# A change to a kernel

A Trainium2 kernel in Tile for eight cores. Each change is traced through the code before it is run; then its result is given, and at the end why.

## The inputs

From the reference program:

~~~python
kernel_name = 'mk_adj_resnorm_d4_adj_64_a9a1d7'
~~~

The reference program's inputs, by name, type and shape, before any split over the cores:

~~~text
x: bfloat16 [8, 2048, 64]
adj: bfloat16 [2048, 2048]
L0_gnn_embedding: bfloat16 [2048, 16]
L0_gnn_weight: bfloat16 [16, 3, 64, 64]
L0_gnn_bias: bfloat16 [16, 64]
L1_gnn_net_params: bfloat16 [8192]
L2_gnn_weight_self: bfloat16 [64, 64]
L2_gnn_weight_neighbor: bfloat16 [64, 64]
L2_gnn_bias: bfloat16 [64]
L3_gnn_weight: bfloat16 [320, 64]
L3_gnn_bias: bfloat16 [64]
~~~

## The kernel

This version passes the check below.

~~~python
import concourse.bass as bass
import concourse.tile as tile
from concourse import mybir
BF = mybir.dt.bfloat16
F32 = mybir.dt.float32
ALU = mybir.AluOpType
ACT = mybir.ActivationFunctionType
BL = (4, 4, 4, 2, 1, 1)
ET = mybir.EngineType
EPS = 1e-5
def input_shard_spec():
    return {"x": (("core_a", "core_b", "hbm"), None, None)}
def kernel(tc, ins, outs):
    nc = tc.nc
    x, adj = ins["x"], ins["adj"]
    emb, w0, b0 = ins["L0_gnn_embedding"], ins["L0_gnn_weight"], ins["L0_gnn_bias"]
    w1 = ins["L1_gnn_net_params"]
    w2s, w2n, b2 = ins["L2_gnn_weight_self"], ins["L2_gnn_weight_neighbor"], ins["L2_gnn_bias"]
    w3, b3 = ins["L3_gnn_weight"], ins["L3_gnn_bias"]
    out = outs[0]
    def bc(ap, axis, n):
        shape = list(ap.shape)
        shape.insert(axis, n)
        return ap.unsqueeze(axis).to_broadcast(shape)
    with tc.tile_pool(name="const", bufs=1) as cp, \
         tc.tile_pool(name="data", bufs=1) as dp, \
         tc.tile_pool(name="work", bufs=3) as wp, \
         tc.tile_pool(name="small", bufs=4) as sp, \
         tc.tile_pool(name="psum", bufs=1, space=bass.MemoryType.PSUM) as pp:
        def mm(o, lhsT, rhs, start):
            nc.tensor.matmul(o, lhsT, rhs, start=start, stop=True, skip_group_check=True)
        def v64(ps):
            return ps.rearrange("p (t f) -> p t f", f=64)
        def big(name):
            return pp.tile([128, 512], F32, tag="big", bufs=4, name=name)
        def wk(name, dt=F32, n=512):
            return pp.tile([128, n], dt, tag="wk", bufs=4, name=name)
        comb = cp.tile([128, 16, 128], BF, name="comb")
        W = cp.tile([128, 8, 3, 64], BF, name="W")
        Rc = cp.tile([128, 64], BF, name="Rc")
        bt = cp.tile([128, 64], BF, name="bt")
        AT = cp.tile([128, 16, 2048], BF, name="AT")
        w0v = w0.rearrange("(j h) k i o -> h k i j o", h=2)
        def loadW(k):
            for h in range(2):
                nc.sync.dma_start(W[h * 64:(h + 1) * 64, :, k, :], w0v[h][k])
        def loadA(k):
            r = slice(b0s[k] * 128, (b0s[k] + BL[k]) * 128)
            nc.sync.dma_start_transpose(AT[:, :, r], adj[r, :])
        b0s = [sum(BL[:k]) for k in range(len(BL))]
        nc.sync.dma_start(comb[:, :, 64:80], emb.rearrange("(t p) d -> p t d", p=128))
        nc.sync.dma_start(comb[:, :, 0:64], x[0].rearrange("(t p) f -> p t f", p=128))
        loadW(0)
        loadW(2)
        nc.sync.dma_start(bt[64:80, :], b0[:, :])
        loadA(0)
        loadW(1)
        for k in range(1, len(BL)):
            loadA(k)
        BD = cp.tile([128, 7, 128], BF, name="BD")
        raw = cp.tile([128, 7, 64], BF, name="raw")
        w1v = w1.rearrange("(l f g) -> f l g", l=2, f=64)
        w3v = w3.rearrange("(k i) o -> i k o", k=5)
        braw = cp.tile([128, 2, 64], BF, name="braw")
        nc.gpsimd.memset(comb[:, :, 80:128], 0.0)
        ident = cp.tile([128, 128], BF, name="ident")
        nc.vector.memset(ident[:], 0.0)
        Sel = cp.tile([128, 8, 2, 64], BF, name="Sel")
        nc.vector.memset(Sel[:], 0.0)
        SelX = cp.tile([128, 2, 64], BF, name="SelX")
        nc.vector.memset(SelX[:], 0.0)
        nc.gpsimd.affine_select(out=ident[:], in_=ident[:], compare_op=ALU.not_equal, fill=1.0,
                                base=0, pattern=[[-1, 128]], channel_multiplier=1)
        nc.gpsimd.affine_select(out=SelX[:], in_=SelX[:], compare_op=ALU.not_equal, fill=1.0, base=0,
                                pattern=[[0, 2], [-1, 64]], channel_multiplier=1)
        nc.gpsimd.affine_select(out=Sel[:], in_=Sel[:], compare_op=ALU.not_equal, fill=1.0, base=-64,
                                pattern=[[-2, 8], [-1, 2], [0, 64]], channel_multiplier=1)
        nc.vector.memset(BD[:], 0.0)
        for h in range(2):
            s = slice(h * 64, (h + 1) * 64)
            nc.sync.dma_start(BD[s, 0:2, s], w1v)
            nc.sync.dma_start(raw[s, 0, :], w2n[:, :])
            nc.sync.dma_start(raw[s, 1, :], w2s[:, :])
            nc.sync.dma_start(raw[s, 2:7, :], w3v)
        nc.sync.dma_start(braw[0:1, 0, :], b2[None, :])
        nc.sync.dma_start(braw[0:1, 1, :], b3[None, :])
        def centre(eng, dst, src, S, axis, n):
            eng.scalar_tensor_tensor(dst, bc(S, axis, 64), -1.0 / 64, src, ALU.mult, ALU.add)
        Wx = cp.tile([128, 8, 64], BF, name="Wx")
        Wm = cp.tile([128, 8, 64], BF, name="Wm")
        Wa = cp.tile([128, 8, 64], BF, name="Wa")
        Wd = wp.tile([128, 8, 64], F32, tag="Wd", bufs=1, name="Wd")
        Sw = cp.tile([128, 3, 8], F32, name="Sw")
        Sb = cp.tile([128, 1], F32, name="Sb")
        AX = mybir.AxisListType.X
        def prepRc():
            nc.vector.memset(Rc[:], 0.0)
            nc.vector.tensor_scalar(Rc[0:64, :], ident[0:64, 0:64], -1.0 / 64, None, ALU.add)
            nc.vector.tensor_reduce(Sb[64:80, :], bt[64:80, :], AX, ALU.add)
            nc.vector.scalar_tensor_tensor(Rc[64:80, :], Sb[64:80, :].to_broadcast([16, 64]), -1.0 / 64,
                                           bt[64:80, :], ALU.mult, ALU.add)
        def prepWx():
            nc.vector.tensor_tensor(Wd[:], W[:, :, 0, :], W[:, :, 2, :], ALU.subtract)
            nc.vector.tensor_reduce(Sw[:, 0, :], Wd[:], AX, ALU.add)
            centre(nc.vector, Wx[:], Wd[:], Sw[:, 0, :], 2, 8)
        def prepW(k, dst):
            nc.vector.tensor_reduce(Sw[:, k, :], W[:, :, k, :], AX, ALU.add)
            centre(nc.vector, dst[:], W[:, :, k, :], Sw[:, k, :], 2, 8)
        pre = cp.tile([128, 5, 64], F32, name="pre")
        Sp = cp.tile([128, 5], F32, name="Sp")
        Sr = cp.tile([128, 2], F32, name="Sr")
        brow = cp.tile([128, 2, 4, 64], BF, name="brow")
        ones = cp.tile([128, 128], BF, name="ones")
        eps = cp.tile([128, 1], F32, name="eps")
        nc.vector.memset(eps[:], EPS)
        def prepRest():
            eng = nc.gpsimd
            for h in range(2):
                s = slice(h * 64, (h + 1) * 64)
                eng.tensor_copy(pre[s, 0, :], raw[s, 0, :])
                eng.tensor_tensor(pre[s, 1, :], raw[s, 1, :], ident[s, s], ALU.add)
                eng.tensor_tensor(pre[s, 3, :], raw[s, 3, :], raw[s, 5, :], ALU.add)
                eng.tensor_tensor(pre[s, 4, :], raw[s, 4, :], raw[s, 6, :], ALU.add)
                eng.tensor_tensor(pre[s, 2, :], raw[s, 2, :], pre[s, 4, :], ALU.subtract)
                eng.tensor_tensor(pre[s, 2, :], pre[s, 2, :], ident[s, s], ALU.add)
                eng.tensor_tensor(pre[s, 4, :], pre[s, 4, :], pre[s, 4, :], ALU.add)
            eng.memset(brow[:], 0.0)
            eng.memset(ones[:], 0.0)
            eng.memset(ones[0:1, :], 1.0)
            nc.vector.tensor_reduce(Sp[:], pre[:], AX, ALU.add)
            nc.vector.tensor_reduce(Sr[0:1, :], braw[0:1], AX, ALU.add)
            for h in range(2):
                s = slice(h * 64, (h + 1) * 64)
                centre(nc.vector, BD[s, 2:7, s], pre[s], Sp[s], 2, 5)
            for k in range(2):
                nc.vector.scalar_tensor_tensor(brow[0:1, k], bc(Sr[0:1, k:k + 1].to_broadcast([1, 64]), 1, 4),
                                               -1.0 / 64, bc(braw[0:1, k], 1, 4), ALU.mult, ALU.add)
        E = cp.tile([128, 8, 2048], BF, name="E")
        xT2 = cp.tile([128, 2048], BF, name="xT2")
        rT = cp.tile([128, 2048], BF, name="rT")
        Ax = dp.tile([128, 16, 2, 64], BF, name="Ax")
        x1 = dp.tile([128, 16, 64], BF, name="x1")
        x2 = dp.tile([128, 16, 64], BF, name="x2")
        x3 = dp.tile([128, 16, 128], BF, name="x3")
        z = dp.tile([128, 16, 64], BF, name="z")
        u = [dp.tile([128, 16, 64], BF, name="u%d" % i) for i in range(4)]
        r3 = z
        xo = dp.tile([128, 4, 256], BF, name="xo")
        xT_2 = dp.tile([128, 16, 128], BF, name="xT_2")
        xT_3 = dp.tile([128, 2048], BF, name="xT_3")
        nc.gpsimd.memset(x3[:, :, 64:128], 0.0)
        ev = E[:, 0:4, :].rearrange("p a b -> p (a b)").rearrange("p (r q) -> p r q", r=8)
        def flat(ap):
            return ap.rearrange("p a b -> p (a b)")
        def ln_stats(ps):
            ss = sp.tile([128, 4], F32, tag="ss", name="ss")
            rs = sp.tile([128, 4], F32, tag="rs", name="rs")
            for t in range(4):
                jk = sp.tile([128, 64], BF, tag="jk", name="jk")
                nc.scalar.activation(jk[:], ps[:, t, :], ACT.Square, scale=0.125,
                                     accum_out=ss[:, t:t + 1])
            return ss, rs
        def ln_apply(ps, dst, st):
            ss, rs = st
            nc.scalar.activation(ss[:], ss[:], ACT.Sqrt, bias=eps[:])
            nc.vector.reciprocal(rs[:], ss[:])
            nc.vector.tensor_tensor(dst, ps, bc(rs[:], 2, 64), ALU.mult)
        def ln_full(y, dst):
            st = sp.tile([128, 4, 6], F32, tag="st", name="st")
            ag = sp.tile([128, 4, 2], F32, tag="ag", name="ag")
            rs = sp.tile([128, 4], F32, tag="rs", name="rs")
            for t in range(4):
                nc.vector.bn_stats(st[:, t, :], y[:, t, :])
            for t in range(4):
                nc.vector.bn_aggr(ag[:, t, :], st[:, t, :])
            nc.scalar.activation(rs[:], ag[:, :, 1], ACT.Sqrt, bias=eps[:])
            nc.vector.reciprocal(rs[:], rs[:])
            for t in range(4):
                nc.vector.tensor_scalar(dst[:, t, :], y[:, t, :], ag[:, t, 0:1], rs[:, t:t + 1],
                                        ALU.subtract, ALU.mult)
        def trblock(src, b, dstT):
            dv = wp.tile([128, 2, 128], BF, tag="xTb", name="xTb") if dstT is None else dstT[:, 2 * b:2 * b + 2, :]
            pt = wk("pt", BF, 256)
            for pr in range(2):
                t = b * 4 + pr * 2
                nc.tensor.transpose(pt[:, pr * 128:(pr + 1) * 128], flat(src[:, t:t + 2, :]), ident[:])
            nc.scalar.copy(dv[:, :, :], pt[:].rearrange("p (a q) -> p a q", q=128))
            return dv
        def projblock(dv, w, udst, b):
            pu = wk("pu")
            for pr in range(2):
                mm(pu[:, pr * 128:(pr + 1) * 128], dv[:, pr, :], BD[:, w, :], pr == 0)
            nc.scalar.copy(udst[:, b * 4:(b + 1) * 4, :], v64(pu[:, 0:256]))
        def dupT(src, n, name):
            pt = wk("pd")
            for t in range(n):
                mm(pt[:, t * 128:(t + 1) * 128], flat(src(t)), ident[:], t == 0)
            o = wp.tile([128, 512], BF, tag="dT", bufs=3, name=name)
            nc.scalar.copy(o[:, 0:n * 128], pt[:, 0:n * 128])
            return o[:, 0:n * 128]
        def newY():
            return wp.tile([128, 8, 512], BF, tag="Y", bufs=4, name="Y")
        def ymul(Y, src, T0, n, np=2):
            s = slice(T0 * 128, (T0 + n) * 128)
            q = slice((T0 % 4) * 128, (T0 % 4 + n) * 128)
            nv = 8 - np
            if np:
                nc.gpsimd.tensor_tensor(Y[:, nv:8, q], E[:, nv:8, s], bc(src, 1, np), ALU.mult)
            nc.vector.tensor_tensor(Y[:, 0:nv, q], E[:, 0:nv, s], bc(src, 1, nv), ALU.mult)
        out0 = []
        def o0(T):
            return out0[T // 8][:, (T % 8) * 64:(T % 8 + 1) * 64]
        def ymm(Y, T0, n, wt):
            for T in range(T0, T0 + n):
                for j in range(8):
                    mm(o0(T), Y[:, j, (T % 4) * 128:(T % 4 + 1) * 128], wt[:, j, :], False)
        def residual(g):
            for T in range(g * 4, g * 4 + 4):
                if T % 8 == 0:
                    out0.append(big("out0"))
                mm(o0(T), rT[:, T * 128:(T + 1) * 128], Rc[:], T % 8 == 0)
        def etr(g):
            pa = wk("pa", BF, 512)
            for t in range(4):
                nc.tensor.transpose(pa[:, t * 128:(t + 1) * 128], comb[:, g * 4 + t, :], ident[:])
            nc.scalar.copy(rT[:, g * 512:(g + 1) * 512], pa[:])
        def esel(g):
            gs = slice(g * 512, (g + 1) * 512)
            for i in (0, 1, 2, 3, -1, 4, 5, 6, 7):
                pb = wk("pe")
                mm(pb[:], flat(SelX[:]) if i < 0 else flat(Sel[:, i]), rT[:, gs], True)
                if i < 0:
                    nc.vector.tensor_copy(xT2[:, gs], pb[:])
                elif i in (2, 5):
                    nc.vector.tensor_copy(E[:, i, gs], pb[:])
                else:
                    nc.scalar.copy(E[:, i, gs], pb[:])
        def xmul(g):
            Y = newY()
            ymul(Y, xT2[:, g * 512:(g + 1) * 512], g * 4, 4)
            return Y
        def xmm(Y, g):
            residual(g)
            ymm(Y, g * 4, 4, Wx)
        def hop1(k):
            ph = wk("hop1")
            n = BL[k]
            for t in range(n):
                T = b0s[k] + t
                for m in range(16):
                    mm(ph[:, t * 64:(t + 1) * 64], AT[:, m, T * 128:(T + 1) * 128], comb[:, m, 0:64],
                       t == 0 and m == 0)
            nc.scalar.copy(Ax[:, b0s[k]:b0s[k] + n], bc(v64(ph[:, 0:n * 64]), 2, 2))
        def dup1(k, Y, np=2):
            d = dupT(lambda t: Ax[:, b0s[k] + t], BL[k], "AxT")
            ymul(Y, d, b0s[k], BL[k], np)
        hop2 = []
        def hop2pairs(k):
            lo, hi = b0s[k], b0s[k] + BL[k]
            for T in range(hi):
                hb = T // 8
                st = len(hop2) <= hb
                if st:
                    hop2.append(big("hop2"))
                for m in (range(lo, hi) if T < lo else range(hi)):
                    mm(hop2[hb][:, (T % 8) * 64:(T % 8 + 1) * 64], AT[:, m, T * 128:(T + 1) * 128],
                       Ax[:, m, 0, :], st)
                    st = False
        def dup2(g):
            AAx = wp.tile([128, 4, 2, 64], BF, tag="AAx", bufs=4, name="AAx")
            hv = v64(hop2[g // 2][:, (g % 2) * 256:(g % 2 + 1) * 256])
            nc.scalar.activation(AAx[:], bc(hv, 2, 2), ACT.Copy, scale=2.0)
            return AAx
        man = tc.manual_schedule(engines={ET.PE, ET.DVE, ET.Activation, ET.Pool})
        man.__enter__()
        prepRc()
        etr(0)
        etr(1)
        esel(0)
        prepWx()
        Yx = {0: xmul(0)}
        etr(2)
        esel(1)
        Yx[1] = xmul(1)
        xmm(Yx[0], 0)
        etr(3)
        esel(2)
        Yx[2] = xmul(2)
        xmm(Yx[1], 1)
        hop1(0)
        esel(3)
        Yx[3] = xmul(3)
        xmm(Yx[2], 2)
        hop2pairs(0)
        Y1 = {0: newY()}
        dup1(0, Y1[0])
        xmm(Yx[3], 3)
        prepW(1, Wm)
        hop1(1)
        ymm(Y1[0], 0, 4, Wm)
        Y1[1] = newY()
        dup1(1, Y1[1])
        hop2pairs(1)
        prepW(2, Wa)
        ymm(Y1[1], 4, 4, Wm)
        hop1(2)
        Y1[2] = newY()
        dup1(2, Y1[2])
        hop2pairs(2)
        hop1(3)
        Y1[3] = newY()
        dup1(3, Y1[3])
        hop2pairs(3)
        hop1(4)
        hop2pairs(4)
        hop1(5)
        hop2pairs(5)
        ORDER = [(0, 0), (0, 1), (0, 2), (0, 3), (1, 0), (1, 1), (1, 2), (2, 0), (3, 0),
                 (1, 3), (2, 1), (3, 1), (2, 2), (3, 2), (2, 3), (3, 3)]
        events = {}
        clock = [0]
        def at(i, fn):
            events.setdefault(i, []).append(fn)
        def run_events():
            for fn in events.pop(clock[0], []):
                fn()
        def hop(src, pre, post, perm=False):
            acc = [None] * 2
            cnt = [0] * 4
            def half(nb):
                return acc[nb // 2][:, (nb % 2) * 256:(nb % 2 + 1) * 256]
            for (mb, nb) in ORDER:
                run_events()
                st = False
                if acc[nb // 2] is None:
                    acc[nb // 2] = big("acc")
                    st = True
                if mb == 0 and pre is not None:
                    pre(nb, half(nb), st)
                    st = False
                for nt in range(4):
                    T = nb * 4 + nt
                    if perm:
                        cols = bass.ds(nb * 512 + nt, 128, step=4)
                    else:
                        cols = slice(T * 128, (T + 1) * 128)
                    for mt in range(4):
                        m = mb * 4 + mt
                        mm(half(nb)[:, nt * 64:(nt + 1) * 64], AT[:, m, cols], src[:, m, :], st)
                        st = False
                cnt[nb] += 1
                if cnt[nb] == 4:
                    post(nb, half(nb))
                clock[0] += 1
        def later(i, src, b, dstT, w, udst, gap=1):
            box = []
            at(i, lambda: box.append(trblock(src, b, dstT)))
            at(i + gap, lambda: projblock(box[0], w, udst, b))
        aa = [dup2(0), dup2(1)]
        d0 = dupT(lambda t: aa[0][:, t], 4, "AAT")
        Y2 = [newY()]
        ymul(Y2[0], d0, 0, 4)
        d1 = dupT(lambda t: aa[1][:, t], 4, "AAT")
        ymm(Y1[2], 8, 4, Wm)
        Y2.append(newY())
        ymul(Y2[1], d1, 4, 4)
        aa += [dup2(2), dup2(3)]
        dup1(4, Y1[3], 0)
        dup1(5, Y1[3], 0)
        ymm(Y2[0], 0, 4, Wa)
        st0 = ln_stats(v64(out0[0][:, 0:256]))
        ymm(Y1[3], 12, 4, Wm)
        def lnx(g, st):
            ln_apply(v64(out0[g // 2][:, (g % 2) * 256:(g % 2 + 1) * 256]), x1[:, g * 4:(g + 1) * 4, :], st)
        def stats(g):
            return ln_stats(v64(out0[g // 2][:, (g % 2) * 256:(g % 2 + 1) * 256]))
        d2 = dupT(lambda t: aa[2][:, t], 4, "AAT")
        Y2.append(newY())
        ymul(Y2[2], d2, 8, 4, 1)
        lnx(0, st0)
        ymm(Y2[1], 4, 4, Wa)
        st1 = stats(1)
        d3 = dupT(lambda t: aa[3][:, t], 4, "AAT")
        Y2.append(newY())
        ymul(Y2[3], d3, 12, 4, 1)
        lnx(1, st1)
        projblock(trblock(x1, 0, None), 0, u[0], 0)
        ymm(Y2[2], 8, 4, Wa)
        st2 = stats(2)
        lnx(2, st2)
        dv1 = trblock(x1, 1, None)
        def blk3():
            ymm(Y2[3], 12, 4, Wa)
            lnx(3, stats(3))
        at(1, lambda: projblock(dv1, 0, u[0], 1))
        at(2, blk3)
        later(4, x1, 2, None, 0, u[0])
        later(6, x1, 3, None, 0, u[0])
        prepRest()
        def post1a(nb, ps):
            nc.scalar.activation(z[:, nb * 4:(nb + 1) * 4, :], v64(ps), ACT.Relu)
            later(clock[0] + 3, z, nb, None, 1, u[1])
        hop(u[0], None, post1a)
        def post1b(nb, ps):
            y = wp.tile([128, 4, 64], F32, tag="y", name="y")
            nc.vector.scalar_tensor_tensor(y[:], v64(ps), 0.0, x1[:, nb * 4:(nb + 1) * 4, :],
                                           ALU.max, ALU.add)
            ln_full(y, x2[:, nb * 4:(nb + 1) * 4, :])
            later(clock[0] + 6, x2, nb, xT_2, 2, u[2])
        hop(u[1], None, post1b)
        def pre2(nb, ps, st):
            mm(ps, ones[:], flat(brow[:, 0]), st)
        def post2(nb, ps):
            for pr in range(2):
                mm(ps[:, pr * 128:(pr + 1) * 128], xT_2[:, 2 * nb + pr, :], BD[:, 3, :], False)
            st = ln_stats(v64(ps))
            ln_apply(v64(ps), x3[:, nb * 4:(nb + 1) * 4, 0:64], st)
            def tr3():
                pt = wk("pt", BF, 512)
                for t in range(4):
                    nc.tensor.transpose(pt[:, t * 128:(t + 1) * 128], x3[:, nb * 4 + t, :], ident[:])
                nc.vector.tensor_copy(xT_3[:, nb * 512:(nb + 1) * 512], pt[:])
            def pj3():
                pu = wk("pu")
                for t in range(4):
                    mm(pu[:, t * 64:(t + 1) * 64], xT_3[:, nb * 512 + t * 128:nb * 512 + (t + 1) * 128],
                       BD[:, 6, 0:64], t == 0)
                nc.scalar.copy(u[3][:, nb * 4:(nb + 1) * 4, :], v64(pu[:, 0:256]))
            at(clock[0] + 5, tr3)
            at(clock[0] + 6, pj3)
        hop(u[2], pre2, post2)
        def post3a(nb, ps):
            for t in range(4):
                mm(ps[:, t * 64:(t + 1) * 64], xT_3[:, nb * 512 + t * 128:nb * 512 + (t + 1) * 128],
                   BD[:, 5, 0:64], False)
            nc.scalar.copy(r3[:, nb * 4:(nb + 1) * 4, :], v64(ps))
        hop(u[3], None, post3a)
        def pre3(nb, ps, st):
            mm(ps, ones[:], flat(brow[:, 1]), st)
            for t in range(4):
                mm(ps[:, t * 64:(t + 1) * 64], xT_3[:, bass.ds(nb * 512 + t, 128, step=4)], BD[:, 4, 0:64], False)
        def post3b(nb, ps):
            st = ln_stats(v64(ps))
            ln_apply(v64(ps), v64(xo[:, nb, :]), st)
        hop(r3, pre3, post3b, perm=True)
        man.__exit__(None, None, None)
        with tc.collective(replica_groups=[list(range(8))], shared_outs=[ev], sems=4) as cc:
            for b in range(4):
                s = slice(b * 256, (b + 1) * 256)
                cc.remote_dma_broadcast_einops(ev[:, :, s], xo[:, b, :],
                                               remote_sem=cc.sems[b], repeat="R p f -> S p R f")
            for b in range(4):
                s = slice(b * 256, (b + 1) * 256)
                cc.wait_inc(cc.sems[b], 16, acquire=[ev[:, :, s]])
                o = out[:, b * 512:(b + 1) * 512, :].rearrange("r (p j) f -> p r (j f)", j=4)
                nc.sync.dma_start(o, ev[:, :, s])
~~~

## The check

Each version is built for the chip and then run in the instruction-level simulator with its race detector on. The run must end, and the outputs must be finite and agree with the reference within bounds. A version can fail by a data race, a semaphore race, a deadlock, NaN or inf, wrong values, a read of memory that it has not written, or a refusal by the build. The simulator fills memory that was never written with NaN and refuses most reads of bytes that still belong to an earlier tile. Tile gives a tile its slot at its first write; tiles of one tag take their slots in the order in which the code first writes them, while other ready work may be reordered; a deadlock over slots is found when the kernel is built.

## Change 1, to the kernel above

~~~diff
--- before.py
+++ after.py
@@ -32,14 +32,17 @@
         def v64(ps):
             return ps.rearrange("p (t f) -> p t f", f=64)
         def big(name):
-            return pp.tile([128, 512], F32, tag="big", bufs=4, name=name)
+            return pp.tile([128, 512], F32, tag="big", bufs=5, name=name)
         def wk(name, dt=F32, n=512):
-            return pp.tile([128, n], dt, tag="wk", bufs=4, name=name)
-        comb = cp.tile([128, 16, 128], BF, name="comb")
+            return pp.tile([128, n], dt, tag="wk", bufs=3, name=name)
+        xn = cp.tile([128, 16, 64], BF, name="xn")
         W = cp.tile([128, 8, 3, 64], BF, name="W")
-        Rc = cp.tile([128, 64], BF, name="Rc")
-        bt = cp.tile([128, 64], BF, name="bt")
+        Rx = cp.tile([128, 64], BF, name="Rx")
+        Re = cp.tile([128, 64], BF, name="Re")
+        bt = cp.tile([16, 64], BF, name="bt")
         AT = cp.tile([128, 16, 2048], BF, name="AT")
+        xT2 = cp.tile([128, 2048], BF, name="xT2")
+        eT = cp.tile([128, 2048], BF, name="eT")
         w0v = w0.rearrange("(j h) k i o -> h k i j o", h=2)
         def loadW(k):
             for h in range(2):
@@ -48,12 +51,19 @@
             r = slice(b0s[k] * 128, (b0s[k] + BL[k]) * 128)
             nc.sync.dma_start_transpose(AT[:, :, r], adj[r, :])
         b0s = [sum(BL[:k]) for k in range(len(BL))]
-        nc.sync.dma_start(comb[:, :, 64:80], emb.rearrange("(t p) d -> p t d", p=128))
-        nc.sync.dma_start(comb[:, :, 0:64], x[0].rearrange("(t p) f -> p t f", p=128))
+        warm = cp.tile([128, 128], BF, name="warm")
+        nc.vector.memset(warm[:], 0.0)
+        nc.vector.memset(eT[:, 0:1024], 0.0)
+        nc.gpsimd.memset(eT[:, 1024:2048], 0.0)
+        for h in range(2):
+            nc.sync.dma_start_transpose(xT2[h * 64:(h + 1) * 64, :], x[0])
+            if h == 0:
+                nc.sync.dma_start_transpose(eT[0:16, :], emb[:, :])
         loadW(0)
         loadW(2)
-        nc.sync.dma_start(bt[64:80, :], b0[:, :])
+        nc.sync.dma_start(bt[:], b0[:, :])
         loadA(0)
+        nc.sync.dma_start(xn[:], x[0].rearrange("(t p) f -> p t f", p=128))
         loadW(1)
         for k in range(1, len(BL)):
             loadA(k)
@@ -62,18 +72,17 @@
         w1v = w1.rearrange("(l f g) -> f l g", l=2, f=64)
         w3v = w3.rearrange("(k i) o -> i k o", k=5)
         braw = cp.tile([128, 2, 64], BF, name="braw")
-        nc.gpsimd.memset(comb[:, :, 80:128], 0.0)
         ident = cp.tile([128, 128], BF, name="ident")
         nc.vector.memset(ident[:], 0.0)
         Sel = cp.tile([128, 8, 2, 64], BF, name="Sel")
         nc.vector.memset(Sel[:], 0.0)
-        SelX = cp.tile([128, 2, 64], BF, name="SelX")
-        nc.vector.memset(SelX[:], 0.0)
+        eps = cp.tile([128, 1], F32, name="eps")
+        nc.vector.memset(eps[:], EPS)
+        wsq = cp.tile([128, 1], F32, name="wsq")
+        nc.scalar.activation(wsq[:], eps[:], ACT.Sqrt)
         nc.gpsimd.affine_select(out=ident[:], in_=ident[:], compare_op=ALU.not_equal, fill=1.0,
                                 base=0, pattern=[[-1, 128]], channel_multiplier=1)
-        nc.gpsimd.affine_select(out=SelX[:], in_=SelX[:], compare_op=ALU.not_equal, fill=1.0, base=0,
-                                pattern=[[0, 2], [-1, 64]], channel_multiplier=1)
-        nc.gpsimd.affine_select(out=Sel[:], in_=Sel[:], compare_op=ALU.not_equal, fill=1.0, base=-64,
+        nc.gpsimd.affine_select(out=Sel[:], in_=Sel[:], compare_op=ALU.not_equal, fill=1.0, base=0,
                                 pattern=[[-2, 8], [-1, 2], [0, 64]], channel_multiplier=1)
         nc.vector.memset(BD[:], 0.0)
         for h in range(2):
@@ -93,12 +102,13 @@
         Sw = cp.tile([128, 3, 8], F32, name="Sw")
         Sb = cp.tile([128, 1], F32, name="Sb")
         AX = mybir.AxisListType.X
-        def prepRc():
-            nc.vector.memset(Rc[:], 0.0)
-            nc.vector.tensor_scalar(Rc[0:64, :], ident[0:64, 0:64], -1.0 / 64, None, ALU.add)
-            nc.vector.tensor_reduce(Sb[64:80, :], bt[64:80, :], AX, ALU.add)
-            nc.vector.scalar_tensor_tensor(Rc[64:80, :], Sb[64:80, :].to_broadcast([16, 64]), -1.0 / 64,
-                                           bt[64:80, :], ALU.mult, ALU.add)
+        def prepR():
+            nc.vector.memset(Rx[:], 0.0)
+            nc.vector.memset(Re[:], 0.0)
+            nc.vector.tensor_scalar(Rx[0:64, :], ident[0:64, 0:64], -1.0 / 64, None, ALU.add)
+            nc.vector.tensor_reduce(Sb[0:16, :], bt[:], AX, ALU.add)
+            nc.vector.scalar_tensor_tensor(Re[0:16, :], Sb[0:16, :].to_broadcast([16, 64]), -1.0 / 64,
+                                           bt[:], ALU.mult, ALU.add)
         def prepWx():
             nc.vector.tensor_tensor(Wd[:], W[:, :, 0, :], W[:, :, 2, :], ALU.subtract)
             nc.vector.tensor_reduce(Sw[:, 0, :], Wd[:], AX, ALU.add)
@@ -111,8 +121,6 @@
         Sr = cp.tile([128, 2], F32, name="Sr")
         brow = cp.tile([128, 2, 4, 64], BF, name="brow")
         ones = cp.tile([128, 128], BF, name="ones")
-        eps = cp.tile([128, 1], F32, name="eps")
-        nc.vector.memset(eps[:], EPS)
         def prepRest():
             eng = nc.gpsimd
             for h in range(2):
@@ -136,8 +144,6 @@
                 nc.vector.scalar_tensor_tensor(brow[0:1, k], bc(Sr[0:1, k:k + 1].to_broadcast([1, 64]), 1, 4),
                                                -1.0 / 64, bc(braw[0:1, k], 1, 4), ALU.mult, ALU.add)
         E = cp.tile([128, 8, 2048], BF, name="E")
-        xT2 = cp.tile([128, 2048], BF, name="xT2")
-        rT = cp.tile([128, 2048], BF, name="rT")
         Ax = dp.tile([128, 16, 2, 64], BF, name="Ax")
         x1 = dp.tile([128, 16, 64], BF, name="x1")
         x2 = dp.tile([128, 16, 64], BF, name="x2")
@@ -175,9 +181,15 @@
                 nc.vector.bn_aggr(ag[:, t, :], st[:, t, :])
             nc.scalar.activation(rs[:], ag[:, :, 1], ACT.Sqrt, bias=eps[:])
             nc.vector.reciprocal(rs[:], rs[:])
-            for t in range(4):
-                nc.vector.tensor_scalar(dst[:, t, :], y[:, t, :], ag[:, t, 0:1], rs[:, t:t + 1],
-                                        ALU.subtract, ALU.mult)
+            nm = sp.tile([128, 4], F32, tag="nm", name="nm")
+            nc.vector.scalar_tensor_tensor(nm[:], ag[:, :, 0], -1.0, rs[:], ALU.mult, ALU.mult)
+            for t in (0, 1):
+                nc.scalar.activation(dst[:, t, :], y[:, t, :], ACT.Identity,
+                                     scale=rs[:, t:t + 1], bias=nm[:, t:t + 1])
+            nc.gpsimd.tensor_scalar(dst[:, 2, :], y[:, 2, :], ag[:, 2, 0:1], rs[:, 2:3],
+                                    ALU.subtract, ALU.mult)
+            nc.vector.tensor_scalar(dst[:, 3, :], y[:, 3, :], ag[:, 3, 0:1], rs[:, 3:4],
+                                    ALU.subtract, ALU.mult)
         def trblock(src, b, dstT):
             dv = wp.tile([128, 2, 128], BF, tag="xTb", name="xTb") if dstT is None else dstT[:, 2 * b:2 * b + 2, :]
             pt = wk("pt", BF, 256)
@@ -195,126 +207,127 @@
             pt = wk("pd")
             for t in range(n):
                 mm(pt[:, t * 128:(t + 1) * 128], flat(src(t)), ident[:], t == 0)
-            o = wp.tile([128, 512], BF, tag="dT", bufs=3, name=name)
+            o = wp.tile([128, 512], BF, tag="dT", bufs=4, name=name)
             nc.scalar.copy(o[:, 0:n * 128], pt[:, 0:n * 128])
             return o[:, 0:n * 128]
         def newY():
             return wp.tile([128, 8, 512], BF, tag="Y", bufs=4, name="Y")
-        def ymul(Y, src, T0, n, np=2):
+        def ymul(Y, src, T0, n, cuts=((0, 2, 1), (2, 8, 0))):
             s = slice(T0 * 128, (T0 + n) * 128)
             q = slice((T0 % 4) * 128, (T0 % 4 + n) * 128)
-            nv = 8 - np
-            if np:
-                nc.gpsimd.tensor_tensor(Y[:, nv:8, q], E[:, nv:8, s], bc(src, 1, np), ALU.mult)
-            nc.vector.tensor_tensor(Y[:, 0:nv, q], E[:, 0:nv, s], bc(src, 1, nv), ALU.mult)
+            for (lo, hi, pool) in cuts:
+                eng = nc.gpsimd if pool else nc.vector
+                eng.tensor_tensor(Y[:, lo:hi, q], E[:, lo:hi, s], bc(src, 1, hi - lo), ALU.mult)
         out0 = []
+        def o0g(g):
+            return out0[g % 2][:, (g // 2) * 256:(g // 2 + 1) * 256]
         def o0(T):
-            return out0[T // 8][:, (T % 8) * 64:(T % 8 + 1) * 64]
+            return o0g(T // 4)[:, (T % 4) * 64:(T % 4 + 1) * 64]
         def ymm(Y, T0, n, wt):
             for T in range(T0, T0 + n):
                 for j in range(8):
                     mm(o0(T), Y[:, j, (T % 4) * 128:(T % 4 + 1) * 128], wt[:, j, :], False)
-        def residual(g):
-            for T in range(g * 4, g * 4 + 4):
-                if T % 8 == 0:
-                    out0.append(big("out0"))
-                mm(o0(T), rT[:, T * 128:(T + 1) * 128], Rc[:], T % 8 == 0)
-        def etr(g):
-            pa = wk("pa", BF, 512)
-            for t in range(4):
-                nc.tensor.transpose(pa[:, t * 128:(t + 1) * 128], comb[:, g * 4 + t, :], ident[:])
-            nc.scalar.copy(rT[:, g * 512:(g + 1) * 512], pa[:])
-        def esel(g):
+        def xmm(Y, T):
+            st = T in (0, 4)
+            if st:
+                out0.append(big("out0"))
+            mm(o0(T), xT2[:, T * 128:(T + 1) * 128], Rx[:], st)
+            mm(o0(T), eT[:, T * 128:(T + 1) * 128], Re[:], False)
+            ymm(Y, T, 1, Wx)
+        def egroup(g, fill):
             gs = slice(g * 512, (g + 1) * 512)
-            for i in (0, 1, 2, 3, -1, 4, 5, 6, 7):
-                pb = wk("pe")
-                mm(pb[:], flat(SelX[:]) if i < 0 else flat(Sel[:, i]), rT[:, gs], True)
-                if i < 0:
-                    nc.vector.tensor_copy(xT2[:, gs], pb[:])
-                elif i in (2, 5):
-                    nc.vector.tensor_copy(E[:, i, gs], pb[:])
+            xs = xT2[:, gs]
+            Y = newY()
+            for j in range(8):
+                pb = big("pe") if j % 4 == 3 else wk("pe")
+                mm(pb[:], flat(Sel[:, j]), eT[:, gs], True)
+                if j in (3, 6):
+                    nc.vector.tensor_copy(E[:, j, gs], pb[:])
                 else:
-                    nc.scalar.copy(E[:, i, gs], pb[:])
-        def xmul(g):
-            Y = newY()
-            ymul(Y, xT2[:, g * 512:(g + 1) * 512], g * 4, 4)
+                    nc.scalar.copy(E[:, j, gs], pb[:])
+                if j == 1:
+                    ymul(Y, xs, g * 4, 4, ((0, 1, 1), (1, 2, 1)))
+                if j in (3, 6, 7):
+                    lo, hi = {3: (2, 4), 6: (4, 6), 7: (6, 8)}[j]
+                    ymul(Y, xs, g * 4, 4, ((lo, hi, 0),))
+                if j % 2 == 1 and fill:
+                    fill.pop(0)()
             return Y
-        def xmm(Y, g):
-            residual(g)
-            ymm(Y, g * 4, 4, Wx)
         def hop1(k):
             ph = wk("hop1")
             n = BL[k]
             for t in range(n):
                 T = b0s[k] + t
                 for m in range(16):
-                    mm(ph[:, t * 64:(t + 1) * 64], AT[:, m, T * 128:(T + 1) * 128], comb[:, m, 0:64],
+                    mm(ph[:, t * 64:(t + 1) * 64], AT[:, m, T * 128:(T + 1) * 128], xn[:, m, :],
                        t == 0 and m == 0)
             nc.scalar.copy(Ax[:, b0s[k]:b0s[k] + n], bc(v64(ph[:, 0:n * 64]), 2, 2))
-        def dup1(k, Y, np=2):
+        def dup1(k, Y, cuts=((0, 2, 1), (2, 8, 0))):
             d = dupT(lambda t: Ax[:, b0s[k] + t], BL[k], "AxT")
-            ymul(Y, d, b0s[k], BL[k], np)
+            ymul(Y, d, b0s[k], BL[k], cuts)
         hop2 = []
-        def hop2pairs(k):
-            lo, hi = b0s[k], b0s[k] + BL[k]
-            for T in range(hi):
-                hb = T // 8
-                st = len(hop2) <= hb
-                if st:
-                    hop2.append(big("hop2"))
-                for m in (range(lo, hi) if T < lo else range(hi)):
-                    mm(hop2[hb][:, (T % 8) * 64:(T % 8 + 1) * 64], AT[:, m, T * 128:(T + 1) * 128],
-                       Ax[:, m, 0, :], st)
-                    st = False
-        def dup2(g):
+        def h2(T, ms):
+            hb = T // 8
+            st = len(hop2) <= hb
+            if st:
+                hop2.append(big("hop2"))
+            for m in ms:
+                mm(hop2[hb][:, (T % 8) * 64:(T % 8 + 1) * 64], AT[:, m, T * 128:(T + 1) * 128],
+                   Ax[:, m, 0, :], st)
+                st = False
+        def hop2old(k):
+            for T in range(b0s[k], b0s[k] + BL[k]):
+                h2(T, range(b0s[k]))
+        def hop2new(k):
+            for T in range(b0s[k] + BL[k]):
+                h2(T, range(b0s[k], b0s[k] + BL[k]))
+        def AAxT(g):
             AAx = wp.tile([128, 4, 2, 64], BF, tag="AAx", bufs=4, name="AAx")
             hv = v64(hop2[g // 2][:, (g % 2) * 256:(g % 2 + 1) * 256])
             nc.scalar.activation(AAx[:], bc(hv, 2, 2), ACT.Copy, scale=2.0)
             return AAx
         man = tc.manual_schedule(engines={ET.PE, ET.DVE, ET.Activation, ET.Pool})
         man.__enter__()
-        prepRc()
-        etr(0)
-        etr(1)
-        esel(0)
+        pw = wk("warm")
+        for i in range(30):
+            mm(pw[:, 0:128], warm[:], warm[:], i == 0)
+        Yx = [egroup(0, [])]
+        prepR()
         prepWx()
-        Yx = {0: xmul(0)}
-        etr(2)
-        esel(1)
-        Yx[1] = xmul(1)
-        xmm(Yx[0], 0)
-        etr(3)
-        esel(2)
-        Yx[2] = xmul(2)
-        xmm(Yx[1], 1)
-        hop1(0)
-        esel(3)
-        Yx[3] = xmul(3)
-        xmm(Yx[2], 2)
-        hop2pairs(0)
-        Y1 = {0: newY()}
-        dup1(0, Y1[0])
-        xmm(Yx[3], 3)
+        def fills(g):
+            return [lambda T=T: xmm(Yx[g], T) for T in range(g * 4, g * 4 + 4)]
+        Yx.append(egroup(1, fills(0)))
+        Yx.append(egroup(2, fills(1)))
+        Yx.append(egroup(3, fills(2)))
+        Y1 = []
+        def block(k, mid, np=None):
+            hop1(k)
+            hop2old(k)
+            for fn in mid:
+                fn()
+            if k < 4:
+                Y1.append(newY())
+            if k < 3:
+                dup1(k, Y1[k])
+            else:
+                dup1(k, Y1[3], ((0, 8, 0),))
+            hop2new(k)
+        f3 = fills(3)
+        block(0, f3[0:2])
+        f3[2]()
+        f3[3]()
         prepW(1, Wm)
-        hop1(1)
         ymm(Y1[0], 0, 4, Wm)
-        Y1[1] = newY()
-        dup1(1, Y1[1])
-        hop2pairs(1)
+        block(1, [])
         prepW(2, Wa)
         ymm(Y1[1], 4, 4, Wm)
-        hop1(2)
-        Y1[2] = newY()
-        dup1(2, Y1[2])
-        hop2pairs(2)
-        hop1(3)
-        Y1[3] = newY()
-        dup1(3, Y1[3])
-        hop2pairs(3)
-        hop1(4)
-        hop2pairs(4)
-        hop1(5)
-        hop2pairs(5)
+        block(2, [])
+        ymm(Y1[2], 8, 2, Wm)
+        block(3, [])
+        ymm(Y1[2], 10, 2, Wm)
+        block(4, [])
+        ymm(Y1[3], 12, 2, Wm)
+        block(5, [])
         ORDER = [(0, 0), (0, 1), (0, 2), (0, 3), (1, 0), (1, 1), (1, 2), (2, 0), (3, 0),
                  (1, 3), (2, 1), (3, 1), (2, 2), (3, 2), (2, 3), (3, 3)]
         events = {}
@@ -325,15 +338,15 @@
             for fn in events.pop(clock[0], []):
                 fn()
         def hop(src, pre, post, perm=False):
-            acc = [None] * 2
+            acc = [None] * 4
             cnt = [0] * 4
             def half(nb):
-                return acc[nb // 2][:, (nb % 2) * 256:(nb % 2 + 1) * 256]
+                return acc[nb][:, 0:256]
             for (mb, nb) in ORDER:
                 run_events()
                 st = False
-                if acc[nb // 2] is None:
-                    acc[nb // 2] = big("acc")
+                if acc[nb] is None:
+                    acc[nb] = big("acc")
                     st = True
                 if mb == 0 and pre is not None:
                     pre(nb, half(nb), st)
@@ -356,45 +369,48 @@
             box = []
             at(i, lambda: box.append(trblock(src, b, dstT)))
             at(i + gap, lambda: projblock(box[0], w, udst, b))
-        aa = [dup2(0), dup2(1)]
-        d0 = dupT(lambda t: aa[0][:, t], 4, "AAT")
-        Y2 = [newY()]
-        ymul(Y2[0], d0, 0, 4)
-        d1 = dupT(lambda t: aa[1][:, t], 4, "AAT")
-        ymm(Y1[2], 8, 4, Wm)
-        Y2.append(newY())
-        ymul(Y2[1], d1, 4, 4)
-        aa += [dup2(2), dup2(3)]
-        dup1(4, Y1[3], 0)
-        dup1(5, Y1[3], 0)
+        Y2, dT2 = [], []
+        def d2(aa):
+            dT2.append(dupT(lambda t: aa[:, t], 4, "AAT"))
+        def y2(g, cuts=((0, 2, 1), (2, 8, 0))):
+            Y2.append(newY())
+            ymul(Y2[g], dT2[g], g * 4, 4, cuts)
+        def lnx(g, st):
+            ln_apply(v64(o0g(g)), x1[:, g * 4:(g + 1) * 4, :], st)
+        def stats(g):
+            return ln_stats(v64(o0g(g)))
+        one = ((0, 1, 1), (1, 8, 0))
+        a0 = AAxT(0)
+        d2(a0)
+        a1 = AAxT(1)
+        a2 = AAxT(2)
+        d2(a1)
+        a3 = AAxT(3)
+        ymm(Y1[3], 14, 2, Wm)
+        d2(a2)
+        d2(a3)
+        y2(0)
+        y2(1)
+        y2(2, one)
         ymm(Y2[0], 0, 4, Wa)
-        st0 = ln_stats(v64(out0[0][:, 0:256]))
-        ymm(Y1[3], 12, 4, Wm)
-        def lnx(g, st):
-            ln_apply(v64(out0[g // 2][:, (g % 2) * 256:(g % 2 + 1) * 256]), x1[:, g * 4:(g + 1) * 4, :], st)
-        def stats(g):
-            return ln_stats(v64(out0[g // 2][:, (g % 2) * 256:(g % 2 + 1) * 256]))
-        d2 = dupT(lambda t: aa[2][:, t], 4, "AAT")
-        Y2.append(newY())
-        ymul(Y2[2], d2, 8, 4, 1)
+        st0 = stats(0)
         lnx(0, st0)
+        y2(3, one)
         ymm(Y2[1], 4, 4, Wa)
         st1 = stats(1)
-        d3 = dupT(lambda t: aa[3][:, t], 4, "AAT")
-        Y2.append(newY())
-        ymul(Y2[3], d3, 12, 4, 1)
         lnx(1, st1)
-        projblock(trblock(x1, 0, None), 0, u[0], 0)
+        b0v = trblock(x1, 0, None)
         ymm(Y2[2], 8, 4, Wa)
+        projblock(b0v, 0, u[0], 0)
         st2 = stats(2)
         lnx(2, st2)
-        dv1 = trblock(x1, 1, None)
+        b1v = trblock(x1, 1, None)
         def blk3():
             ymm(Y2[3], 12, 4, Wa)
             lnx(3, stats(3))
-        at(1, lambda: projblock(dv1, 0, u[0], 1))
-        at(2, blk3)
-        later(4, x1, 2, None, 0, u[0])
+        at(0, lambda: projblock(b1v, 0, u[0], 1))
+        at(1, blk3)
+        later(3, x1, 2, None, 0, u[0])
         later(6, x1, 3, None, 0, u[0])
         prepRest()
         def post1a(nb, ps):
~~~

### Trace

**Step 1. Hunks in order.**
- `big` goes to 5 slots and `wk` to 3, so 8 PSUM banks as before.
- `comb`, `Rc`, `rT` and `SelX` go. `xn`, `Rx`, `Re`, `eT`, `warm` and `wsq` come; `bt` becomes 16 rows and `xT2` moves up.
- `xT2` and `eT[0:16]` are filled by transposing DMAs; `eT` is zeroed first.
- `Sel` takes base 0, and `prepRc` becomes `prepR`.
- `ln_full` splits its last op over three engines and adds `nm`.
- Tag `dT` gets 4 slots, `ymul` takes `cuts`, and `o0` maps groups to `out0[g % 2]`.
- `egroup` and `xmm` replace `etr`, `esel`, `xmul` and `residual`.
- `hop2pairs` splits into `h2`, `hop2old` and `hop2new`; `dup2` becomes `AAxT`.
- The schedule uses `block`; `hop` keeps one `acc` bank per `nb`; the tail is reordered.

**Step 2. New operands.** `xT2[h*64:(h+1)*64, :]` receives x[0] transposed: 2048 by 64 becomes 64 by 2048, for both halves. `eT[0:16, :]` receives emb transposed. Both are bf16 into SBUF, issued from `nc.sync`, as are the `loadA` transposes, so only one transposing queue exists; the Trainium skill's DMA page warns about two. It also says a source with free size under 128 may fall back to a rearranged pattern. As elements, 64·2048 over 16 engines is 8192 each, under 65,535. Rows 16 to 127 of `eT` come from the two memsets, with the DMA ordered by Tile over the same tile. `Sel` with base 0 is one where p = 2j + c, hence rows 0 to 15, matching `eT`. `Rx` rows 64 to 127 are zero, so the duplicated x counts once. `Re` rows 16 up are zero. Nothing here is unwritten.

**Step 3. LayerNorm split.** `nm` = -mean·rs, then Identity gives y·rs + nm, equal to (y - mean)·rs. The gpsimd op reads `y`, `ag` and `rs`, all SBUF. Slices 0 to 3 of `dst` are all written. The arithmetic agrees.

**Step 4. `out0` banks and start flags.** T=0 runs `st = T in (0, 4)`, true, and appends `out0[0]`; T=4 appends `out0[1]`. Group 2 goes to `out0[0][:, 256:512]`, with T=8 not starting. The start at T=0 cleared the bits of the whole bank, so T=8's first matmul overwrites. T=15 uses `out0[1][:, 448:512]`. Each region is seeded by `Rx`, then receives `Re` and `Wx`. `lnx` and `stats` use the same `o0g`. Sound.

**Step 5. `egroup` order.** For j=1, `E` 0 and 1 exist before the two gpsimd cuts. At j=3 the cut (2,4), at j=6 (4,6), at j=7 (6,8): each `E[:, j]` is copied before use. Fills pop at j=1, 3, 5, 7, four in all, matching four T values. `prepR` and `prepWx` are written before the first fill.

**Step 6. Slots.** `Y`: four `Yx`, then `Y1[0]` after `xmm(Yx[0], ...)` in `egroup(1)`; `Y1[3]` takes `Yx[3]`, whose reads ended with `f3[3]()`. `y2(3)` takes `Y1[3]`'s slot, after `ymm(Y1[3], 14, 2, Wm)`. `dT` holds four AAT tiles after the AxT tiles are consumed. `big`: two `out0` and two `hop2` stay live, leaving one. At hop 1, `hop2` is released by `AAxT`, giving three for `acc` 0, 1 and 2; `acc[3]` comes at clock 3, after `lnx(2)` and `blk3` at clock 1. No cycle.

**Step 7. `h2` start flag.** The lines are

`st = len(hop2) <= hb`, `if st: hop2.append(big("hop2"))`, `for m in ms:` with `st = False` inside.

Does every `hop2` tile get a matmul with start true? `b0s` = 0, 4, 8, 12, 14, 15. `block(0)` runs `hop2old(0)`: T in 0..3, with `h2(T, range(b0s[k]))` = `range(0)`. At T=0, `hop2` is empty, so st is true and the tile is appended; the loop over `ms` has no trips, so no matmul is issued and st is lost. At T=1, 2, 3, `len(hop2)` is 1, so st is false, again with empty loops.

Then `hop2new(0)`: T=0, `range(0, 4)`. `len(hop2) <= 0` is false, so start is false for m=0. T=1 to 3 likewise. `hop2old(1)` for T=4..7 with m 0..3 and `hop2new(1)` for T=0..7 with m 4..7 also pass false. No matmul into `hop2[0]` ever starts.

For `hop2[1]`: `hop2old(2)`, T=8, `range(8)`, st true on m=0, so that bank is cleared properly. The defect is confined to tiles 0 to 7.

**Step 8. What lies under `hop2[0]`.** The Trainium skill's PSUM page says a matmul without first_mm accumulates where the bit is set and overwrites where it is clear, and that a group lacking it adds onto whatever is there. Before `hop2[0]`, `big` hands out eight `pe` tiles and two `out0`, over five slots. Two slots stay with `out0`; the other three carry `pe` tiles in turn. A `pe` matmul is `mm(pb[:], ..., True)` over all 512 columns, setting every bit in that bank. The slot that `hop2[0]` takes at its first write thus very probably holds embedding rows from a `pe` tile with all bits set. No memset intervenes, and engine copies do not clear bits. So hop2[0] = stale embedding values + A(Ax).

**Step 9. Where it shows.** `AAxT(0)` and `AAxT(1)` read `hop2[0]` and double it; `d2` and `y2` carry it through `ymm(Y2[0], 0, 4, Wa)` and `ymm(Y2[1], 4, 4, Wa)` into `out0` and so x1 groups 0 and 1. Every later hop mixes all tiles through the adjacency. The stale values are finite inputs, so the error is finite. An alternative is that the simulator treats the accumulating matmul as a read of an earlier tile's bytes and stops there; the printed lines do not settle it. A never-used slot would hold the simulator's NaN fill, but eight `pe` tiles make that unlikely.

**Step 10. Rest of the tail.** `half(nb)` is `acc[nb][:, 0:256]`, with start at each first touch, through `pre` where present. `hop1` reads `xn`, loaded by DMA. `warm` matmuls write `pw`, which nobody reads. These hold.

**Step 11. Forecast.** The lost start in `h2`, caused by the empty `range(0)` of `hop2old(0)`, occurs on every schedule. The likely first symptom is finite wrong values; a refusal over another tile's data ranks second.

Verdict before the run: it gives wrong values (chance of passing: 5 in 100).

### Result

The version read memory that it had not written, or went out of bounds.

~~~text
concourse.bass_interp.WorkerFailure: Worker process crashed during simulation: 1 (exit code 1), 2 (exit code 1), 3 (exit code 1), 4 (exit code 1), 5 (exit code 1), 6 (exit code 1), 7 (exit code 1), 8 (exit code 1)
Worker 1 raised RuntimeError: Attempt to read data for psum tensor hop2_540 (id: 37) accessed memory that's potentially conflicting with
- pe_390 (line 35, id: 27)
(The other workers' errors are in this exception's `raised`, and on stderr.)
~~~

## Trying a fix

Step 7 found it. The refused tensor hop2_540 (id 37) is `hop2[0]`, appended under an empty `range(0)`; its later matmuls never start, so they accumulate over the bytes of pe_390 (id 27), step 8's earlier tile. The start must reach a real matmul.

~~~diff
--- before.py
+++ after.py
@@ -268,4 +268,6 @@
         hop2 = []
         def h2(T, ms):
+            if not ms:
+                return
             hb = T // 8
             st = len(hop2) <= hb
~~~

`hop2old(0)` now appends nothing, so T=0, m=0 in `hop2new(0)` takes the slot with start true and clears the bank; later columns overwrite first and then add. `hop2[1]` still starts at T=8, m=0. The tile count and slot order of `big` stay as they were. The remaining risk is a hidden fault in the reordered tail, the transposed loads or the split LayerNorm, none of which shows one when recounted. Chance of passing: 87 in 100.

The patched version passed the check.

The run confirms that skipping an empty `ms` removes the refusal, and that nothing else in change 1 as patched fails the check; the patched version was not run on a chip. This cures the fault: the start now goes to a matmul that is issued. The skipped calls issued none, so no overlap and no part of the change is given up. No other `h2` call has an empty range. The pass does not test each hunk alone.

## Why change 1 failed

A start flag clears a bank only through a matmul that carries it. By the Trainium skill's PSUM page, a matmul without first_mm adds to what is there where the bit is set.

Before the change, `hop2pairs(0)` took `range(hi)` for T=0, four trips, in the same pass that appended the tile, so the start could not be lost.

A chip would be harmed (not run): embedding values would be added silently.

The trace in hindsight. Steps 7 and 8 reached the cause. Step 9 went wrong: it offered the refusal as an alternative, said "the printed lines do not settle it", and ranked finite wrong values first.

The check's own text points to it: the simulator "refuses most reads of bytes that still belong to an earlier tile". A matmul with start false into set bits reads its destination, and Step 8 had already found it very probable that the bits were set and the bytes belonged to a `pe` tile. The run therefore stops there, before any output can be compared. Step 11 repeated Step 9's ranking.

Step 8's counts stand: j=3 and j=7 in four `egroup` calls give eight `pe` tiles, and `out0` takes two slots. The tail and the slot order, which Steps 6 and 10 passed, also held in the patched version.

To carry over. When a loop issues matmuls and a flag outside it decides which one starts a PSUM bank, run the case where the loop has no trips. If the start is lost on a reused slot whose written-bits are still set, expect this simulator to refuse the stale read before values are compared.
